# A change to a kernel

A Trainium2 kernel in Tile. Each change is traced through the code before it is run; then its result is given, and at the end why.

## The inputs

From the reference program:

~~~python
kernel_name = 'mk_adj_preln_d2_adj_1024_4aee23'
def setup_inputs(seed: int = 0):
    np.random.seed(seed)
    _w = jnp.asarray
    def _rec_inputs():
        import jax
        import jax.numpy as jnp
        _gk = jax.random.key(seed)
        x = -0.0003929 + 0.9999 * jax.random.normal(jax.random.fold_in(_gk, 1), (32, 512, 1024), jnp.float32)
        _a = jax.random.bernoulli(jax.random.fold_in(_gk, 2), 0.015625, (512, 512))
        _a = jnp.logical_or(_a, jnp.swapaxes(_a, -1, -2))
        _a = jnp.logical_or(_a, jnp.eye(512, dtype=bool))
        _af = _a.astype(jnp.float32)
        _af = _af * jax.random.uniform(jax.random.fold_in(_gk, 3), (512, 512), jnp.float32, 0.05, 0.198159)
        adj = _af
        return x, adj
    x, adj = _rec_inputs()
    def _L0_gnn_setup():
        import jax, jax.numpy as jnp
        import numpy as np
        NEG_SLOPE = 0.01
        key = jax.random.key(seed)
        k1, k2, k3, k4, k5 = jax.random.split(key, 5)
        B, C, N, O = (32, 512, 1024, 512)
        x = jax.random.normal(k1, (B, C, N), dtype=jnp.float32)
        wq = jax.random.normal(k2, (C,), dtype=jnp.float32) * (1.0 / np.sqrt(C))
        wk = jax.random.normal(k3, (C,), dtype=jnp.float32) * (1.0 / np.sqrt(C))
        wm = jax.random.normal(k4, (O, C), dtype=jnp.float32) * (1.0 / np.sqrt(C))
        bm = jax.random.normal(k5, (O,), dtype=jnp.float32) * 0.01
        return {'x': x, 'wq': wq, 'wk': wk, 'wm': wm, 'bm': bm}
    _L0_gnn_all = _L0_gnn_setup()
    _L0_gnn_in = {k: v for k, v in _L0_gnn_all.items() if k in ('wq', 'wk', 'bm', )}
    del _L0_gnn_all
    def _L1_gnn_setup():
        import jax, jax.numpy as jnp
        import numpy as np
        DIM = 199
        K_HOP = 3
        def _khop_support(n, k):
            A = np.eye(n, dtype=np.float64)
            idx = np.arange(n)
            A[idx, (idx + 1) % n] = 1.0
            A[(idx + 1) % n, idx] = 1.0
            S = np.linalg.matrix_power(A, k)
            return (S > 0).astype(np.float32)
        key = jax.random.key(seed)
        kx, kk = jax.random.split(key)
        batch, n, f = (256, DIM, 1024)
        x = jax.random.normal(kx, (batch, n, f), dtype=jnp.float32)
        support = jnp.asarray(_khop_support(n, K_HOP))
        limit = float(np.sqrt(6.0 / (n + n)))
        kernel = jax.random.uniform(kk, (n, n), minval=-limit, maxval=limit, dtype=jnp.float32)
        bias = jnp.zeros((f,), dtype=jnp.float32)
        return {'x': x, 'support': support, 'kernel': kernel, 'bias': bias}
    _L1_gnn_all = _L1_gnn_setup()
    _L1_gnn_in = {k: v for k, v in _L1_gnn_all.items() if k in ('bias', )}
    del _L1_gnn_all
    return {
        "x": x,
        "adj": adj,
        "L0_gnn_wq": _L0_gnn_in["wq"],
        "L0_gnn_wk": _L0_gnn_in["wk"],
        "L0_gnn_bm": _L0_gnn_in["bm"],
        "L1_gnn_bias": _L1_gnn_in["bias"],
    }
~~~

## The kernel

This version passes the check below.

~~~python
from contextlib import ExitStack
import concourse.bass as bass
import concourse.tile as tile
from concourse import mybir
from concourse.bass import ts
from concourse.masks import make_identity, make_lower_triangular, make_upper_triangular
from concourse._compat import with_exitstack
F32 = mybir.dt.float32
BF16 = mybir.dt.bfloat16
U32 = mybir.dt.uint32
AF = mybir.ActivationFunctionType
ALU = mybir.AluOpType
AX = mybir.AxisListType
P = 128
HALF = 512
SLOPE = 0.01
EPS = 1e-5
DATA = 126
PAIRS = 63
QUAD = 32
ROUND = 12582912.0
FAR = -1.0e30
ORDER = (4, 3, 5, 2, 6, 1, 7, 0, 8)
DONE = mybir.DependencyInfo(mybir.DependencyClass.Sync, mybir.DependencyReason.DATA)
@with_exitstack
def kernel_body(
    ctx: ExitStack,
    tc: tile.TileContext,
    x: bass.AP,
    adj: bass.AP,
    wq: bass.AP,
    wk: bass.AP,
    bm: bass.AP,
    bias: bass.AP,
    out: bass.AP,
):
    nc = tc.nc
    B, C, N = x.shape
    NC = C // P
    NN = N // P
    NH = N // HALF
    NB = N // DATA + 1
    NQ = N * QUAD // P
    W = C + 1
    HP = P // 2
    const = ctx.enter_context(tc.tile_pool(name="const", bufs=1))
    xp = ctx.enter_context(tc.tile_pool(name="xp", bufs=7))
    yp = ctx.enter_context(tc.tile_pool(name="yp", bufs=8))
    hp = ctx.enter_context(tc.tile_pool(name="hp", bufs=NC))
    vp = ctx.enter_context(tc.tile_pool(name="vp", bufs=6))
    vsp = ctx.enter_context(tc.tile_pool(name="vsp", bufs=5))
    tp = ctx.enter_context(tc.tile_pool(name="tp", bufs=3))
    gp = ctx.enter_context(tc.tile_pool(name="gp", bufs=1))
    wp = ctx.enter_context(tc.tile_pool(name="wp", bufs=1))
    sp = ctx.enter_context(tc.tile_pool(name="sp", bufs=2))
    dr = ctx.enter_context(tc.tile_pool(name="dr", bufs=1, space=bass.MemoryType.DRAM))
    ps = ctx.enter_context(tc.tile_pool(name="ps", bufs=2, space=bass.MemoryType.PSUM))
    ps_s = ctx.enter_context(tc.tile_pool(name="ps_s", bufs=1, space=bass.MemoryType.PSUM))
    adjn = gp.tile([P, NC, C], F32, tag="G", name="adjn")
    nc.sync.dma_start(adjn, adj.rearrange("(r p) c -> p r c", p=P))
    wqk = const.tile([P, NC, QUAD], F32, name="wqk")
    nc.vector.memset(wqk, 0.0)
    nc.scalar.dma_start(wqk[:, :, 0], wq.rearrange("(c p) -> p c", p=P))
    nc.scalar.dma_start(wqk[:, :, 1], wk.rearrange("(c p) -> p c", p=P))
    bm_sb = const.tile([P, NC], F32, name="bm_sb")
    nc.scalar.dma_start(bm_sb, bm.rearrange("(c p) -> p c", p=P))
    bias_sb = const.tile([P, N], F32, name="bias_sb")
    nc.scalar.dma_start(bias_sb, bias.partition_broadcast(P))
    ident = const.tile([P, P], F32, name="ident")
    make_identity(nc, ident)
    before = const.tile([P, P], F32, name="before")
    make_lower_triangular(nc, before, diag=False)
    low = vp.tile([P, P], F32, tag="v", name="low")
    make_lower_triangular(nc, low, diag=True)
    up = vp.tile([P, P], F32, tag="v", name="up")
    make_upper_triangular(nc, up, diag=False)
    mask_a = const.tile([P, HP], F32, name="mask_a")
    nc.vector.tensor_copy(mask_a[0:HP, :], before[0:HP, 0:HP])
    nc.vector.tensor_copy(mask_a[HP:P, :], low[HP:P, HP:P])
    mask_b = const.tile([P, HP], F32, name="mask_b")
    nc.vector.tensor_copy(mask_b[0:HP, :], up[0:HP, 0:HP])
    nc.vector.tensor_copy(mask_b[HP:P, :], up[HP:P, HP:P])
    nc.vector.memset(mask_b[:, 0:1], 1.0)
    ones = const.tile([P, HP], F32, name="ones")
    nc.vector.memset(ones, 1.0)
    eps_sb = const.tile([P, 1], F32, name="eps_sb")
    nc.vector.memset(eps_sb, EPS)
    nbm = const.tile([P, NC], F32, name="nbm")
    nc.vector.tensor_scalar(nbm, bm_sb, -1.0, None, ALU.mult)
    vds = [dr.tile([NB * P, W], F32, name=f"vd_{i}") for i in range(2)]
    tds = [dr.tile([NB * HP, 3 * W], F32, name=f"td_{i}") for i in range(2)]
    qds = [dr.tile([P // QUAD, NQ], F32, name=f"qd_{i}") for i in range(2)]
    pad = vp.tile([P, W], F32, tag="v", name="pad")
    nc.vector.memset(pad, 0.0)
    nc.vector.memset(pad[:, C : C + 1], FAR)
    for i in range(2):
        for h in range(NB):
            nc.sync.dma_start(vds[i][ts(h, P), :], pad)
    wmT = const.tile([P, NC, C], F32, name="wmT")
    for c in range(NC):
        pt = ps.tile([P, HALF], F32, tag="mm", name=f"pt_{c}")
        for o in range(NC):
            nc.tensor.transpose(pt[:, ts(o, P)], adjn[:, o, ts(c, P)], ident)
        nc.vector.tensor_copy(wmT[:, c, :], pt)
    wsq = const.tile([P, NC, C], F32, name="wsq")
    nc.gpsimd.tensor_tensor(wsq, adjn, adjn, ALU.mult)
    steps = []
    def at(t, f, *args):
        steps.append((t, len(steps), f, args))
    class Batch:
        pass
    def load(s, c):
        t = xp.tile([P, N], F32, tag="x", name=f"x_{s.b}_{c}")
        nc.sync.dma_start(t, x[s.b, ts(c, P), :])
        s.x[c] = t
    def reload(s, c):
        t = yp.tile([P, N], F32, tag="y", name=f"y_{s.b}_{c}")
        nc.sync.dma_start(t, x[s.b, ts(c, P), :])
        s.x[c] = t
    def shift(s, c):
        nc.gpsimd.tensor_scalar(s.x[c], s.x[c], bm_sb[:, c : c + 1], 1.0, ALU.add, ALU.mult)
    def stats(s, layer, c):
        if c == 0:
            s.mv = sp.tile([P, NC, 2], F32, tag=f"mv{layer}", name=f"mv{layer}_{s.b}")
        st = sp.tile([P, NH, 6], F32, tag=f"st{layer}", name=f"st{layer}_{s.b}_{c}")
        for i in range(NH):
            nc.vector.bn_stats(st[:, i, :], s.x[c][:, ts(i, HALF)])
        nc.vector.bn_aggr(s.mv[:, c, :], st.rearrange("p i s -> p (i s)"))
    def norm(s, layer):
        s.std = sp.tile([P, NC], F32, tag=f"std{layer}", name=f"std{layer}_{s.b}")
        nc.scalar.activation(s.std, s.mv[:, :, 1], AF.Sqrt, bias=eps_sb)
    def slopes(s, layer):
        s.rstd = sp.tile([P, NC], F32, tag=f"rstd{layer}", name=f"rstd{layer}_{s.b}")
        nc.vector.reciprocal(s.rstd, s.std)
        s.nmr = sp.tile([P, NC], F32, tag=f"nmr{layer}", name=f"nmr{layer}_{s.b}")
        nc.vector.scalar_tensor_tensor(s.nmr, s.mv[:, :, 0], -1.0, s.rstd, ALU.mult, ALU.mult)
        s.h = []
    def relu(s, layer, c):
        h = s.x[c]
        if layer == 1:
            h = hp.tile([P, N], F32, tag="h", name=f"h_{s.b}_{c}")
        nc.scalar.activation(
            h, s.x[c], AF.Relu, bias=s.nmr[:, c : c + 1], scale=s.rstd[:, c : c + 1]
        )
        s.h.append(h)
        if layer == 1:
            nc.gpsimd.tensor_tensor(s.x[c], s.x[c], bias_sb, ALU.add)
    def scores(s):
        pq = ps_s.tile([P, NQ], F32, tag="small", name=f"pq_{s.b}")
        for c in range(NC):
            for g in range(P // QUAD):
                nc.tensor.matmul(
                    pq[ts(g, QUAD), :], wqk[:, c, :], s.h[c][:, ts(g, NQ)],
                    start=(c == 0), stop=(c == NC - 1),
                )
        s.qr = wp.tile([P, NQ], F32, tag="junk", name=f"qr_{s.b}")
        nc.vector.tensor_copy(s.qr, pq)
        qd = qds[s.b % 2]
        nc.sync.dma_start(qd, s.qr[0:P:QUAD, :])
        s.qrow = wp.tile([P, N], F32, tag="qrow", name=f"qrow_{s.b}")
        nc.sync.dma_start(s.qrow, qd.rearrange("g n -> (g n)").partition_broadcast(P))
    def columns(s):
        pr = ps_s.tile([P, NQ // P, P], F32, tag="small", name=f"pr_{s.b}")
        for i in range(NQ // P):
            nc.tensor.transpose(pr[:, i, :], s.qr[:, ts(i, P)], ident)
        s.qk = sp.tile([P, 2, NN], F32, tag="qk", name=f"qk_{s.b}")
        for t in range(2):
            nc.vector.tensor_copy(
                s.qk[:, t, :].rearrange("p (g i) -> p g i", i=NQ // P),
                pr.rearrange("p i (g r) -> p g i r", r=QUAD)[:, :, :, t],
            )
    def factors(s):
        qmax = sp.tile([P, 1], F32, tag="qmax", name=f"qmax_{s.b}")
        nc.vector.tensor_reduce(qmax, s.qrow, AX.X, ALU.max)
        s.nq = sp.tile([P, 2], F32, tag="nq", name=f"nq_{s.b}")
        nc.vector.tensor_scalar(s.nq[:, 0:1], qmax, -1.0, None, ALU.mult)
        nc.vector.tensor_scalar(s.nq[:, 1:2], qmax, -SLOPE, None, ALU.mult)
        s.top = sp.tile([P, NN], F32, tag="top", name=f"top_{s.b}")
        nc.vector.tensor_scalar(s.top, s.qk[:, 1, :], qmax, 0.0, ALU.add, ALU.max)
        s.B = sp.tile([P, NN], F32, tag="B", name=f"B_{s.b}", bufs=4)
        nc.scalar.activation(s.B, s.top, AF.Exp, scale=SLOPE - 1.0)
        s.cnt = sp.tile([P, 3, NN], F32, tag="cnt", name=f"cnt_{s.b}")
        s.sgn = sp.tile([P, NN], F32, tag="sgn", name=f"sgn_{s.b}")
    def rank(s, j):
        qc = s.qk[:, 0, j : j + 1]
        junk = wp.tile([P, N], BF16, tag="junk", name=f"junk_{s.b}_{j}")
        first = 0.0
        if j:
            nc.vector.tensor_scalar(
                junk[:, 0 : j * P], s.qrow[:, 0 : j * P], qc, None, ALU.is_le, ALU.add,
                accum_out=s.cnt[:, 0, j : j + 1],
            )
            first = s.cnt[:, 0, j : j + 1]
        nc.vector.tensor_scalar(
            junk[:, j * P :], s.qrow[:, j * P :], qc, first, ALU.is_lt, ALU.add,
            accum_out=s.cnt[:, 1, j : j + 1],
        )
        nc.vector.scalar_tensor_tensor(
            junk[:, ts(j, P)], s.qrow[:, ts(j, P)], qc, before, ALU.is_equal, ALU.mult,
            accum_out=s.cnt[:, 2, j : j + 1],
        )
    def lower(s, j):
        junk = wp.tile([P, N], BF16, tag="junk2", name=f"junk2_{s.b}_{j}")
        nc.scalar.activation(
            junk, s.qrow, AF.Sign, bias=s.qk[:, 1, j : j + 1], accum_out=s.sgn[:, j : j + 1]
        )
    def pairs(rk, name, s):
        n = rk.shape[1]
        pair = sp.tile([P, n], F32, tag=f"pair{name}", name=f"pair{name}_{s.b}")
        nc.vector.tensor_scalar(pair, rk, 0.5, -0.25, ALU.mult, ALU.add)
        nc.vector.tensor_scalar(pair, pair, ROUND, -ROUND, ALU.add, ALU.add)
        block = sp.tile([P, n], F32, tag=f"block{name}", name=f"block{name}_{s.b}")
        nc.vector.tensor_scalar(
            block, pair, 1.0 / PAIRS, 0.5 / PAIRS - 0.5, ALU.mult, ALU.add
        )
        nc.vector.tensor_scalar(block, block, ROUND, -ROUND, ALU.add, ALU.add)
        return pair, block
    def to_rows(s, i):
        n = NN // 2
        j = slice(i * n, i * n + n)
        rk = sp.tile([P, n], F32, tag="rk", name=f"rk_{s.b}_{i}")
        nc.vector.tensor_tensor(rk, s.cnt[:, 1, j], s.cnt[:, 2, j], ALU.add)
        pair, block = pairs(rk, "q", s)
        nc.vector.tensor_scalar(rk, rk, float(HP), 1.0, ALU.mult, ALU.add)
        nc.vector.scalar_tensor_tensor(rk, pair, 1.0 - P, rk, ALU.mult, ALU.add)
        s.idx[i] = sp.tile([P, n], U32, tag="idx", name=f"idx_{s.b}_{i}", bufs=4)
        nc.vector.scalar_tensor_tensor(s.idx[i], block, HP + 1.0, rk, ALU.mult, ALU.add)
    def from_rows(s):
        rk = sp.tile([P, NN], F32, tag="rk2", name=f"rk2_{s.b}")
        nc.vector.tensor_scalar(rk, s.sgn, -0.5, N / 2.0, ALU.mult, ALU.add)
        nc.vector.tensor_scalar(rk, rk, ROUND, -ROUND, ALU.add, ALU.add)
        pair, block = pairs(rk, "r", s)
        s.idg = sp.tile([P, NN], U32, tag="idg", name=f"idg_{s.b}", bufs=3)
        nc.vector.scalar_tensor_tensor(s.idg, pair, 1.0, block, ALU.add, ALU.add)
        nc.vector.scalar_tensor_tensor(rk, pair, -2.0, rk, ALU.mult, ALU.add)
        s.arg = sp.tile([P, 2, NN], F32, tag="arg", name=f"arg_{s.b}", bufs=3)
        nc.vector.tensor_scalar(s.arg[:, 0, :], rk, SLOPE - 1.0, 1.0, ALU.mult, ALU.add)
        nc.vector.tensor_tensor(rk, rk, s.top, ALU.mult)
        nc.vector.tensor_scalar(rk, rk, SLOPE - 1.0, None, ALU.mult)
        nc.vector.scalar_tensor_tensor(
            s.arg[:, 1, :], s.arg[:, 0, :], s.nq[:, 0:1], rk, ALU.mult, ALU.add
        )
    def value(s, j):
        pv = ps.tile([P, HALF], F32, tag="mm", name=f"pv_{s.b}_{j}")
        for c in range(NC):
            nc.tensor.matmul(
                pv, s.h[c][:, ts(j, P)], wmT[:, c, :], start=(c == 0), stop=(c == NC - 1)
            )
        s.pv[j] = pv
    def spread(s, j):
        v = vp.tile([P, W], F32, tag="v", name=f"v_{s.b}_{j}")
        nc.scalar.copy(v[:, 0:C], s.pv.pop(j))
        s.v[j] = v
    def scatter(s, j):
        v = s.v.pop(j)
        nc.gpsimd.tensor_copy(v[:, C:W], s.qk[:, 0, j : j + 1])
        i = nc.gpsimd.indirect_dma_start(
            vds[s.b % 2][:, :],
            bass.IndirectOffsetOnAxis(ap=s.idx[j // 4][:, j % 4 : j % 4 + 1], axis=0),
            v[:, :], None,
        )
        for k in s.sc:
            tc.declare_no_dep(
                i.ins, k, query=mybir.DependencyQuery.ANY_SYNC, reason="ranks differ, so rows do"
            )
        s.sc.append(i.ins)
    def fetch(s):
        for i in range(0, NB, 3):
            t = vsp.tile([P, 3, W], F32, tag="vs", name=f"vs_{s.b}_{i}")
            for n in range(3):
                h = ORDER[i + n]
                s.vs[h] = t[:, n, :]
                d = nc.sync.dma_start(t[:, n, :], vds[s.b % 2][ts(h, P), :])
                for k in s.sc:
                    tc.add_manual_dep(d.ins, k.name, DONE, reason="any of them may hold a row")
    def keep(s):
        td = tds[s.b % 2]
        for h in range(NB):
            nc.sync.dma_start(td[ts(h, HP), 2 * W :], s.vs[h][0:HP, :])
    def weights(s):
        q = sp.tile([P, 2, NB], F32, tag="q", name=f"q_{s.b}")
        for h in range(NB):
            nc.vector.tensor_copy(q[:, 0, h : h + 1], s.vs[h][:, C:W])
            nc.vector.tensor_copy(q[:, 1, NB - 1 - h : NB - h], s.vs[h][:, C:W])
        s.w = sp.tile([P, 2, NB], F32, tag="w", name=f"w_{s.b}")
        nc.scalar.activation(s.w[:, 0, :], q[:, 0, :], AF.Exp, bias=s.nq[:, 0:1])
        nc.scalar.activation(
            s.w[:, 1, :], q[:, 1, :], AF.Exp, bias=s.nq[:, 1:2], scale=SLOPE
        )
    def later(s):
        s.e = e = sp.tile([P, 2, NB], F32, tag="e", name=f"e_{s.b}")
        nc.vector.memset(e, 0.0)
        for h in range(NB - 2, -1, -1):
            nc.vector.tensor_tensor(
                e[:, :, h : h + 1], e[:, :, h + 1 : h + 2], s.w[:, :, h + 1 : h + 2], ALU.add
            )
    def totals(s):
        pd = ps_s.tile([P, NB], F32, tag="small", name=f"pd_{s.b}")
        for k, mask in enumerate((mask_a, mask_b)):
            nc.tensor.matmul(pd[ts(k, HP), :], mask, s.w[:, k, :], start=True, stop=False)
            nc.tensor.matmul(
                pd[ts(k, HP), :], ones, s.e[:, k, :], start=False, stop=True
            )
        s.den = sp.tile([P, NB], F32, tag="den", name=f"den_{s.b}")
        nc.vector.tensor_copy(s.den, pd)
    def stationary(s, i):
        s.sm[i] = []
        for k, (mask, row) in enumerate(((mask_a, 0), (mask_b, HP))):
            m = sp.tile([P, HP], F32, tag="sm", name=f"sm_{s.b}_{i}_{k}", bufs=4)
            nc.scalar.activation(
                m, mask, AF.Identity, bias=ident[:, row : row + 1],
                scale=s.w[:, k, NB - 1 - i : NB - i],
            )
            s.sm[i].append(m)
    def scan(s, i):
        p = ps.tile([P, C], F32, tag="sc", name=f"sc_{s.b}_{i}", bufs=3)
        for k, h in enumerate((NB - 1 - i, i)):
            nc.tensor.matmul(
                p[ts(k, HP), :], s.sm[i][k], s.vs[h][:, 0:C], start=True, stop=True
            )
        s.sm.pop(i)
        s.pt[i] = p
    def sums(s, i):
        p = s.pt.pop(i)
        ha, hb = NB - 1 - i, i
        if i < NB - 1:
            nc.scalar.copy(s.vs[ha - 1][0:1, 0:C], p[0:1, :])
            nc.scalar.copy(s.vs[hb + 1][HP : HP + 1, 0:C], p[HP : HP + 1, :])
        t = tp.tile([P, W], F32, tag="t", name=f"t_{s.b}_{i}")
        nc.scalar.copy(t[:, 0:C], p)
        nc.vector.tensor_copy(t[:, C:W], s.den[:, ha : ha + 1])
        td = tds[s.b % 2]
        nc.sync.dma_start(td[ts(ha, HP), 0:W], t[0:HP, :])
        nc.sync.dma_start(td[ts(hb, HP), W : 2 * W], t[HP:P, :])
    def gather(s, j):
        if j == 0:
            s.g = gp.tile([P, NN, 3 * W], F32, tag="G", name=f"g_{s.b}")
        nc.gpsimd.indirect_dma_start(
            s.g[:, j, :], None,
            tds[s.b % 2][:, :], bass.IndirectOffsetOnAxis(ap=s.idg[:, j : j + 1], axis=0),
        )
    def excess(s):
        s.cf = sp.tile([P, 3, NN], F32, tag="cf", name=f"cf_{s.b}")
        c = s.cf[:, 2, :]
        nc.vector.tensor_tensor(c, s.g[:, :, 3 * W - 1], s.arg[:, 0, :], ALU.mult)
        nc.vector.tensor_tensor(c, c, s.arg[:, 1, :], ALU.add)
        nc.scalar.activation(c, c, AF.Exp)
    def divide(s):
        g, cf = s.g, s.cf
        den = sp.tile([P, NN], F32, tag="dn", name=f"dn_{s.b}")
        nc.vector.tensor_tensor(den, g[:, :, 2 * W - 1], s.B, ALU.mult)
        nc.vector.tensor_tensor(den, den, g[:, :, W - 1], ALU.add)
        nc.vector.tensor_tensor(den, den, cf[:, 2, :], ALU.add)
        nc.vector.reciprocal(cf[:, 0, :], den)
        nc.vector.tensor_tensor(cf[:, 1, :], cf[:, 0, :], s.B, ALU.mult)
        nc.vector.tensor_tensor(cf[:, 2, :], cf[:, 0, :], cf[:, 2, :], ALU.mult)
    def combine(s, j):
        r = s.g[:, j, 0:C]
        nc.scalar.mul(r, r, s.cf[:, 0, j : j + 1])
        for k in (1, 2):
            nc.vector.scalar_tensor_tensor(
                r, s.g[:, j, k * W : k * W + C], s.cf[:, k, j : j + 1], r, ALU.mult, ALU.add
            )
    def turn(s, i, o):
        pt = ps.tile([P, HALF], F32, tag="tr", name=f"tr_{s.b}_{i}_{o}")
        for j in range(4):
            nc.tensor.transpose(pt[:, ts(j, P)], s.g[:, 4 * i + j, ts(o, P)], ident)
        xh = s.x[o][:, ts(i, HALF)]
        nc.vector.scalar_tensor_tensor(xh, pt, nbm[:, o : o + 1], xh, ALU.max, ALU.add)
    def propagate(s, c, i):
        pg = ps.tile([P, HALF], F32, tag="mm", name=f"pg_{s.b}_{c}_{i}")
        for r in range(NC):
            nc.tensor.matmul(
                pg, wsq[:, r, ts(c, P)], s.h[r][:, ts(i, HALF)],
                start=(r == 0), stop=(r == NC - 1),
            )
        s.pg[c, i] = pg
    def finish(s, c, i):
        xh = s.x[c][:, ts(i, HALF)]
        nc.vector.tensor_tensor(xh, xh, s.pg.pop((c, i)), ALU.add)
        if i == NH - 1:
            nc.sync.dma_start(out[s.b, ts(c, P), :], s.x[c])
    T = 80.0
    for b in range(B):
        s = Batch()
        s.b, s.pv, s.v, s.sm, s.pt, s.pg = b, {}, {}, {}, {}, {}
        s.x, s.vs, s.idx, s.sc = {}, {}, {}, []
        t0 = b * T
        for c in range(NC):
            at(t0 + (-4, -3, -2, 12)[c], load, s, c)
            at(t0 + (10, 13, 16, 24)[c], stats, s, 0, c)
            at(t0 + 34 + 2.6 * c, relu, s, 0, c)
        at(t0 + 29, norm, s, 0)
        at(t0 + 33, slopes, s, 0)
        at(t0 + 46, scores, s)
        at(t0 + 49, columns, s)
        at(t0 + 64, factors, s)
        for j in range(NN):
            at(t0 + 65 + 3.5 * j, rank, s, j)
            at(t0 + 65 + 3.5 * j, lower, s, j)
            at(t0 + 54 + 4.4 * j, value, s, j)
            at(t0 + 58.5 + 4.4 * j, spread, s, j)
            at(t0 + (82 if j < 4 else 92) + 1.6 * j, scatter, s, j)
        at(t0 + 79.5, to_rows, s, 0)
        at(t0 + 93.5, to_rows, s, 1)
        at(t0 + 101, from_rows, s)
        at(t0 + 120, fetch, s)
        at(t0 + 158, weights, s)
        at(t0 + 158, keep, s)
        at(t0 + 161, later, s)
        at(t0 + 166, totals, s)
        for i in range(NB):
            at(t0 + 162 + 8 * i, stationary, s, i)
            at(t0 + 168 + 8 * i, scan, s, i)
            at(t0 + 170 + 8 * i, sums, s, i)
        for j in range(NN):
            at(t0 + 242 + 1.6 * j, gather, s, j)
        for c in range(NC):
            at(t0 + 230 + 3 * c, reload, s, c)
            at(t0 + 256 + 2 * c, shift, s, c)
        at(t0 + 280, excess, s)
        at(t0 + 283, divide, s)
        for j in range(NN):
            at(t0 + 284 + 2.5 * j, combine, s, j)
        for i in range(2):
            for o in range(NC):
                at(t0 + 295 + 10 * i + 1.5 * o, turn, s, i, o)
        for c in range(NC):
            at(t0 + 307 + 2.5 * c, stats, s, 1, c)
            at(t0 + 322 + 2.6 * c, relu, s, 1, c)
        at(t0 + 317, norm, s, 1)
        at(t0 + 321, slopes, s, 1)
        for c in range(NC):
            for i in range(NH):
                u = 2 * c + i
                at(t0 + 333 + 4.4 * u, propagate, s, c, i)
                at(t0 + 337.5 + 4.4 * u, finish, s, c, i)
    steps.sort(key=lambda e: e[:2])
    with tc.manual_schedule():
        for _, _, f, args in steps:
            f(*args)
_INS = ["x", "adj", "L0_gnn_wq", "L0_gnn_wk", "L0_gnn_bm", "L1_gnn_bias"]
def kernel(**inputs):
    import numpy as _np
    import concourse.bacc as _bacc
    import concourse.tile as _tile
    from concourse import mybir as _mybir
    from concourse.bass_utils import run_bass_kernel_spmd as _run
    nc = _bacc.Bacc("TRN2", target_bir_lowering=False, num_devices=1)
    arrays, args = {}, []
    for name in _INS:
        a = _np.ascontiguousarray(inputs[name])
        arrays[f"in_{name}_dram"] = a
        args.append(
            nc.dram_tensor(f"in_{name}_dram", a.shape, _mybir.dt.from_np(a.dtype), kind="ExternalInput").ap()
        )
    shape = inputs["x"].shape
    args.append(nc.dram_tensor("out_0_dram", shape, _mybir.dt.float32, kind="ExternalOutput").ap())
    with _tile.TileContext(nc) as tc:
        kernel_body(tc, *args)
    r = _run(nc, [arrays], core_ids=[0])
    return r.results[0]["out_0_dram"]
~~~

## The check

Each version is built for the chip and then run in the instruction-level simulator with its race detector on. The run must end, and the outputs must be finite and agree with the reference within bounds. A version can fail by a data race, a semaphore race, a deadlock, NaN or inf, wrong values, a read of memory that it has not written, or a refusal by the build. The simulator fills memory that was never written with NaN and refuses most reads of bytes that still belong to an earlier tile. Tile gives a tile its slot at its first write; tiles of one tag take their slots in the order in which the code first writes them, while other ready work may be reordered; a deadlock over slots is found when the kernel is built. The race detector takes semaphore waits and drains, with what follows from them, as order. Queue order serves between TensorE's matmuls and transposes, except in the row-tile case below; on another engine it does not order a compute instruction's write after an earlier compute instruction's read, whatever the distance. It also counts as data races, when nothing orders them, two engines on one PSUM bank and 32-partition quadrant, reads included; two matmuls from different row tiles of one tiling mode into one bank and quadrant; and two Pool instructions in which different Q7 cores both read or both write the same 16 partitions, the cores being counted from each operand's start partition. A wait on an engine's compute instruction covers its earlier compute instructions. Most reads of SBUF or PSUM bytes last written under another tensor's name are refused, padding included.

## Change 1, to the kernel above

~~~diff
--- before.py
+++ after.py
@@ -45,9 +45,9 @@
     HP = P // 2
     const = ctx.enter_context(tc.tile_pool(name="const", bufs=1))
     xp = ctx.enter_context(tc.tile_pool(name="xp", bufs=7))
-    yp = ctx.enter_context(tc.tile_pool(name="yp", bufs=8))
+    yp = ctx.enter_context(tc.tile_pool(name="yp", bufs=7))
     hp = ctx.enter_context(tc.tile_pool(name="hp", bufs=NC))
-    vp = ctx.enter_context(tc.tile_pool(name="vp", bufs=6))
+    vp = ctx.enter_context(tc.tile_pool(name="vp", bufs=8))
     vsp = ctx.enter_context(tc.tile_pool(name="vsp", bufs=5))
     tp = ctx.enter_context(tc.tile_pool(name="tp", bufs=3))
     gp = ctx.enter_context(tc.tile_pool(name="gp", bufs=1))
@@ -380,18 +380,18 @@
         nc.vector.tensor_tensor(xh, xh, s.pg.pop((c, i)), ALU.add)
         if i == NH - 1:
             nc.sync.dma_start(out[s.b, ts(c, P), :], s.x[c])
-    T = 80.0
+    T = 82.0
     for b in range(B):
         s = Batch()
         s.b, s.pv, s.v, s.sm, s.pt, s.pg = b, {}, {}, {}, {}, {}
         s.x, s.vs, s.idx, s.sc = {}, {}, {}, []
         t0 = b * T
         for c in range(NC):
-            at(t0 + (-4, -3, -2, 12)[c], load, s, c)
-            at(t0 + (10, 13, 16, 24)[c], stats, s, 0, c)
+            at(t0 + (-50, -47, -44, 10)[c], load, s, c)
+            at(t0 + (-30, -26, -22, 22)[c], stats, s, 0, c)
             at(t0 + 34 + 2.6 * c, relu, s, 0, c)
-        at(t0 + 29, norm, s, 0)
-        at(t0 + 33, slopes, s, 0)
+        at(t0 + 27, norm, s, 0)
+        at(t0 + 32, slopes, s, 0)
         at(t0 + 46, scores, s)
         at(t0 + 49, columns, s)
         at(t0 + 64, factors, s)
@@ -400,41 +400,41 @@
             at(t0 + 65 + 3.5 * j, lower, s, j)
             at(t0 + 54 + 4.4 * j, value, s, j)
             at(t0 + 58.5 + 4.4 * j, spread, s, j)
-            at(t0 + (82 if j < 4 else 92) + 1.6 * j, scatter, s, j)
+            at(t0 + (82 if j < 4 else 89) + 1.6 * j, scatter, s, j)
         at(t0 + 79.5, to_rows, s, 0)
         at(t0 + 93.5, to_rows, s, 1)
         at(t0 + 101, from_rows, s)
-        at(t0 + 120, fetch, s)
-        at(t0 + 158, weights, s)
-        at(t0 + 158, keep, s)
-        at(t0 + 161, later, s)
-        at(t0 + 166, totals, s)
+        at(t0 + 114, fetch, s)
+        at(t0 + 138, weights, s)
+        at(t0 + 138, keep, s)
+        at(t0 + 140, later, s)
+        at(t0 + 146, totals, s)
         for i in range(NB):
-            at(t0 + 162 + 8 * i, stationary, s, i)
-            at(t0 + 168 + 8 * i, scan, s, i)
-            at(t0 + 170 + 8 * i, sums, s, i)
+            at(t0 + 144 + 8.5 * i, stationary, s, i)
+            at(t0 + 150 + 8.5 * i, scan, s, i)
+            at(t0 + 152 + 8.5 * i, sums, s, i)
         for j in range(NN):
-            at(t0 + 242 + 1.6 * j, gather, s, j)
-        for c in range(NC):
-            at(t0 + 230 + 3 * c, reload, s, c)
-            at(t0 + 256 + 2 * c, shift, s, c)
-        at(t0 + 280, excess, s)
-        at(t0 + 283, divide, s)
+            at(t0 + 224 + 1.6 * j, gather, s, j)
+        for c in range(NC):
+            at(t0 + 255 + 3 * c, reload, s, c)
+            at(t0 + 264 + 3 * c, shift, s, c)
+        at(t0 + 258, excess, s)
+        at(t0 + 261, divide, s)
         for j in range(NN):
-            at(t0 + 284 + 2.5 * j, combine, s, j)
+            at(t0 + 262 + 2.5 * j, combine, s, j)
         for i in range(2):
             for o in range(NC):
-                at(t0 + 295 + 10 * i + 1.5 * o, turn, s, i, o)
-        for c in range(NC):
-            at(t0 + 307 + 2.5 * c, stats, s, 1, c)
-            at(t0 + 322 + 2.6 * c, relu, s, 1, c)
-        at(t0 + 317, norm, s, 1)
-        at(t0 + 321, slopes, s, 1)
+                at(t0 + 274 + 10 * i + 1.5 * o, turn, s, i, o)
+        for c in range(NC):
+            at(t0 + 287 + 2.5 * c, stats, s, 1, c)
+            at(t0 + 302 + 2.6 * c, relu, s, 1, c)
+        at(t0 + 296, norm, s, 1)
+        at(t0 + 301, slopes, s, 1)
         for c in range(NC):
             for i in range(NH):
                 u = 2 * c + i
-                at(t0 + 333 + 4.4 * u, propagate, s, c, i)
-                at(t0 + 337.5 + 4.4 * u, finish, s, c, i)
+                at(t0 + 341 + 4.4 * u, propagate, s, c, i)
+                at(t0 + 345.5 + 4.4 * u, finish, s, c, i)
     steps.sort(key=lambda e: e[:2])
     with tc.manual_schedule():
         for _, _, f, args in steps:
~~~

### Trace

1. The diff in order.
- `yp` goes from 8 to 7 slots and `vp` from 6 to 8.
- `T` goes from 80 to 82.
- Layer 0 `load`, `stats`, `norm` and `slopes` times move (tags x, mv0, st0).
- `scatter` j>=4 moves from 92 to 89 (v, idx, vds).
- `fetch`, `weights`, `keep`, `later`, `totals` move earlier (vs, q, w, e, den, small).
- The scan loop starts at 144 with pitch 8.5 (sm, sc, t, tds).
- `gather` moves to 224; `reload` to 255+3c, `shift` to 264+3c (G, y).
- `excess`, `divide`, `combine`, `turn`, layer 1 `stats`/`norm`/`slopes`/`relu` move about 20 earlier.
- `propagate` moves to 341+4.4u, `finish` to 345.5+4.4u (mm, h, y).

2. Space. Padded to 32 bytes: const 22880; x 7*4096=28672; y 28672; h 16384; v 8*2080=16640; vs 5*6176=30880; t 3*2080=6240; G 8*1539*4=49248; wp 2048+4096+2048=8192. The `sp` tags add about 4256, of which sm is 1024. The sum is about 212064, against about 212800 (about 208 KiB). It fits by about 0.75 KiB. The change itself adds 2*2080-4096=64 bytes, so the lost y slot pays for the v slots.

3. x slots, 7. Loads of b are at t0-50, -47, -44, +10, and the last reader is `value` j=7 at 84.8. Batch b+1 loads at 32, 35, 38: 4+3=7 live. Its c=3 is at 92, after 84.8. Batch b+2 starts at 114. Each slot is freed by an earlier step.

4. Is mv0, allocated at t0-30, overwritten before `slopes` at 32? It has two slots and the next batch first writes at 52, so it is not. `s.mv` is rebound by layer 1 only at 287. `stats` at -30 follows the load at -50.

5. v slots, 8. Spreads run 58.5 to 89.3, so eight slots hold a whole batch. The next batch starts at 140.5, after the last scatter at 89+11.2=100.2. Is `s.idx[1]` there for scatter j=4? `to_rows` 1 is at 93.5 and scatter 4 at 89+6.4=95.4, so yes.

6. vs slots, 5. `fetch` of b at 114 follows the last scatter, and the loop over `s.sc` records the waits. Batch b takes slots 0, 1, 2; b+1 at 196 takes 3, 4, 0. Slot 0 holds h=4,3,5, last read by `scan` i=5 at 150+42.5=192.5, before 196. In the code before the change that fetch was at 200 and scan 5 at 208. The third fetch DMA there was written before its slot's last reader, but that reader was on TensorE, and nothing it needed stood behind the fetch on the sync queue: `sums` 4 moves its carries with `nc.scalar.copy`, and its t slot came from earlier stores. Such a wait is harmless only when the release does not depend on the blocked queue.

7. DRAM and scan. `sums` i=8 is at 152+68=220, and gather starts at 224. Batch b+2 writes the same td from `keep` at 138+164=302, after gather 7 at 235.2. Its scatters start at 246, after fetch 114. w lives 138 to 212 with two slots, next writes 220 and 302. `totals` at 146 follows `later` at 140. These orders hold.

8. G, one slot: gather 224 to `turn` i=1,o=3 at 288.5; the next gather is 306. h, four slots: relu 302 to `propagate` 371.8; the next relu is 384. B has four slots (64 to 261, next 146, 228, 310), and arg and idg have three each: they hold.

9. mm, two slots. `propagate` u=7 at 371.8 and `finish` at 376.3 fall at 43.8 and 48.3 of the batch four later; its `value` starts at 54. There is no overlap across users. Inside the loop the third propagate is at 349.8, after finish 0 at 345.5. qk, qrow and small keep their old spacing.

10. y slots, now 7. Batch 0 reloads at 255, 258, 261, 264 and takes all of four slots. Last users are `finish` (c,1), u=2c+1: 349.9, 358.7, 367.5, 376.3. Batch 1 reloads at 337, 340, 343, 346. The first three take slots 4, 5, 6. The fourth, `y_1_3` at 346, needs an eighth slot or a released one. Is any of batch 0's four released by 346? The earliest, `y_0_0`, is still read at 349.9, so none is.

11. Can the wait be met later, as in step 6? The release of `y_0_0` depends on all its accessors, and the last is `nc.sync.dma_start(out[s.b, ts(c, P), :], s.x[c])` in `finish(0,1)`. The blocked write is `nc.sync.dma_start(t, x[s.b, ts(c, P), :])` in `reload`. Both are on the sync queue, and the steps are emitted under `tc.manual_schedule()` in sorted order, 346 before 349.9. The reload waits for slot 0; slot 0 waits for a store written behind it on the same queue. The stores of `y_0_1` to `y_0_3` stand further back, and batch 1's own y tiles are freed later still.

12. Would the old depth close it? With eight slots, `y_1_3` takes the eighth, and batch 2 starts at 419, after 376.3. So the cycle comes from 7 slots with reload 255 and finish 345.5. It needs no timing variation; batch 1 is enough.

13. Weighing. No race or unwritten read was found in the moved phases, and space holds. The y cycle is certain if the manual schedule keeps the sync queue's written order; only reordering of the store ahead of the reload would avoid it. The forecast is a slot deadlock, found as the kernel is built.

Verdict before the run: it deadlocks (chance of passing: 10 in 100).

### Result

The version deadlocked.

~~~text
DeadlockException: Deadlock detected!
Tile y_1_3_1888 (needed by I-1889, InstDMACopy from kernel.py::118) is waiting for a slot of tag 'y' of pool 'yp' (bufs=7); all of that tag's slots are held by y_0_0_1227, y_0_1_1246, y_0_2_1267, y_0_3_1288, y_1_0_1816, y_1_1_1835, y_1_2_1861.
If the tiles on a line above must be live at the same time, raise bufs= for their tag or give some of them another tag.
  line 459, in kernel: with _tile.TileContext(nc) as tc:
~~~

## Trying a fix

Steps 10 and 11 found this fault: `y_1_3_1888` is the fourth reload, at 346. The message's seven holders are the three other tiles of batch 1 and all four of batch 0, and `y_0_0_1227` is stored only at 349.9.

~~~diff
--- before.py
+++ after.py
@@ -417,5 +417,5 @@
             at(t0 + 224 + 1.6 * j, gather, s, j)
         for c in range(NC):
-            at(t0 + 255 + 3 * c, reload, s, c)
+            at(t0 + (255, 258, 261, 269)[c], reload, s, c)
             at(t0 + 264 + 3 * c, shift, s, c)
         at(t0 + 258, excess, s)
~~~

The fourth reload of batch 1 moves to 351, behind the store of `y_0_0` at 349.9, so its wait looks only backwards; the next batches repeat this at 433 after 431.9. `shift` at 273 and `turn` at 278.5 still follow. Space stays at 212064 of about 212800 bytes, where an eighth y slot would not fit. The remaining risk is a race in the moved phases that the deadlock hid; none was found on recounting. Chance of passing: 87 in 100.

The patched version passed the check.

The run confirms that the deadlock is gone and that no second fault stood behind it for the check; the patched version was not run on a chip. It cures the fault: the reload now comes behind the store that frees its slot. It gives up lead: the fourth reload stands 4 before its `shift`, not 9. Moving `propagate` and `finish` 4 earlier would be another place to mend; that was not run.

## Why change 1 failed

Under the manual schedule, the release of a slot must not depend on something written behind the waiting instruction on its own queue; this follows from the code and the message together. A release that is merely written later can be harmless, as step 6 shows. The kernel before the change also reloaded `y_1_3`, at 319, ahead of the first store of batch 0, at 341.9, but its eighth slot protected it.

On a chip. The build stops while the instructions are being ordered, so no program exists and nothing reaches a chip.

The trace in hindsight. The forecast was right. Steps 10 and 11 decided it, and both hold. Step 9 is false in "qk, qrow and small keep their old spacing": `totals`, which writes the small tile `pd`, moved from 166 to 146, and the last `scatter` reading qk moved from 103.2 to 100.2. Neither makes a fault: `pd` is copied out in its own step, and qk has two slots. Step 6 is too strict in its last sentence: the release may depend on the blocked queue where what it needs stands ahead of the waiting instruction, as the earlier stores of t did. Its "third fetch DMA" is not the third of the nine DMAs in `fetch` but those into the third tile. Step 13 left open whether the store could be reordered ahead of the reload; the result settles that it was not. The patched version passed with `yp` still at seven slots, so moving the one reload was enough.

To carry over. When a pool loses a slot, or its load or release times move, under a manual schedule, list the live tiles at each first write across neighbouring batches. Check that nothing the release of the needed slot depends on is emitted behind the waiting instruction on the same queue, or needs what that instruction writes.
